# Two-layer graph network in raw Bass: masked multi-head attention with residual layer norm, then degree-normalised aggregation with residual layer norm

A Trainium2 kernel in raw Bass, reviewed for correctness before it was run.

## The reference

~~~python
import numpy as np
import jax
import jax.numpy as jnp
def _softmax(x, axis=-1):
    return jax.nn.softmax(x, axis=axis)
def _gelu(x):
    return jax.nn.gelu(x, approximate=True)
def _silu(x):
    return jax.nn.silu(x)
def _sigmoid(x):
    return jax.nn.sigmoid(x)
def _layernorm(x, axis=-1, eps=1e-05):
    m = jnp.mean(x, axis=axis, keepdims=True)
    v = jnp.var(x, axis=axis, keepdims=True)
    return (x - m) / jnp.sqrt(v + eps)
def _scatter_add(tgt, idx, src, axis=0):
    return tgt.at[idx].add(src)
def _segment_sum(src, seg, n):
    return jax.ops.segment_sum(src, seg, n)
kernel_name = 'mk_adj_resnorm_d2_adj_r2_9e34f1'
def setup_inputs(seed: int=0):
    np.random.seed(seed)
    _w = jnp.asarray
    def _rec_inputs():
        import jax
        import jax.numpy as jnp
        _gk = jax.random.key(seed)
        x = -0.0005207 + 1.001 * jax.random.normal(jax.random.fold_in(_gk, 1), (4096, 256), jnp.float32)
        _w = (1.0 + jnp.arange(4096, dtype=jnp.float32)) ** (-0.5)
        _w = _w / _w.mean()
        _pij = jnp.clip(0.00195312 * _w[:, None] * _w[None, :], 0.0, 1.0)
        _a = jax.random.uniform(jax.random.fold_in(_gk, 2), (4096, 4096)) < _pij
        _af = _a.astype(jnp.float32)
        adj = _af
        return (x, adj)
    x, adj = _rec_inputs()
    def _L0_gnn_setup():
        import jax, jax.numpy as jnp
        import numpy as np
        N = 2048
        INPUT_DIM = 256
        KEY_DIM = 64
        OUT_DIM = 256
        N_HEADS = 8
        IDENTITY_BIAS = 0.01
        MASK_VAL = 1e+16
        def _xavier(key, shape, gain=np.sqrt(2.0)):
            std = gain * np.sqrt(2.0 / (shape[-2] + shape[-1]))
            return jax.random.normal(key, shape, dtype=jnp.float32) * np.float32(std)
        key = jax.random.key(seed)
        kx, ka, kk, kq, kv, ko = jax.random.split(key, 6)
        node_matrix = jax.random.normal(kx, (N, INPUT_DIM), dtype=jnp.float32)
        adjacency_matrix = jax.random.bernoulli(ka, 0.01, (N, N)).astype(jnp.float32)
        Wks = _xavier(kk, (N_HEADS, INPUT_DIM, KEY_DIM))
        Wqs = _xavier(kq, (N_HEADS, INPUT_DIM, KEY_DIM))
        Wvs = _xavier(kv, (N_HEADS, INPUT_DIM, KEY_DIM))
        Wo = _xavier(ko, (N_HEADS, KEY_DIM, OUT_DIM))
        return {'node_matrix': node_matrix, 'adjacency_matrix': adjacency_matrix, 'Wks': Wks, 'Wqs': Wqs, 'Wvs': Wvs, 'Wo': Wo}
    _L0_gnn_all = _L0_gnn_setup()
    _L0_gnn_in = {k: v for k, v in _L0_gnn_all.items() if k in ('Wks', 'Wqs', 'Wvs', 'Wo')}
    del _L0_gnn_all
    def _L1_gnn_setup():
        import jax, jax.numpy as jnp
        import numpy as np
        N = 8192
        F_IN = 256
        F_OUT = 256
        key = jax.random.key(seed)
        k = jax.random.split(key, 6)
        h = jax.random.normal(k[0], (N, F_IN), dtype=jnp.float32)
        adj = jax.random.uniform(k[1], (N, N), dtype=jnp.float32)
        W_neigh = jax.random.normal(k[2], (F_OUT, F_IN), dtype=jnp.float32) * (1.0 / np.sqrt(F_IN))
        b_neigh = jax.random.normal(k[3], (F_OUT,), dtype=jnp.float32) * 0.01
        W_self = jax.random.normal(k[4], (F_OUT, F_IN), dtype=jnp.float32) * (1.0 / np.sqrt(F_IN))
        b_self = jax.random.normal(k[5], (F_OUT,), dtype=jnp.float32) * 0.01
        return {'h': h, 'adj': adj, 'W_neigh': W_neigh, 'b_neigh': b_neigh, 'W_self': W_self, 'b_self': b_self}
    _L1_gnn_all = _L1_gnn_setup()
    _L1_gnn_in = {k: v for k, v in _L1_gnn_all.items() if k in ('W_neigh', 'b_neigh', 'W_self', 'b_self')}
    del _L1_gnn_all
    return {'x': x, 'adj': adj, 'L0_gnn_Wks': _L0_gnn_in['Wks'], 'L0_gnn_Wqs': _L0_gnn_in['Wqs'], 'L0_gnn_Wvs': _L0_gnn_in['Wvs'], 'L0_gnn_Wo': _L0_gnn_in['Wo'], 'L1_gnn_W_neigh': _L1_gnn_in['W_neigh'], 'L1_gnn_b_neigh': _L1_gnn_in['b_neigh'], 'L1_gnn_W_self': _L1_gnn_in['W_self'], 'L1_gnn_b_self': _L1_gnn_in['b_self']}
def reference(x, adj, L0_gnn_Wks, L0_gnn_Wqs, L0_gnn_Wvs, L0_gnn_Wo, L1_gnn_W_neigh, L1_gnn_b_neigh, L1_gnn_W_self, L1_gnn_b_self):
    import jax
    import jax.numpy as jnp
    def _L0_gnn_ref(node_matrix, adjacency_matrix, Wks, Wqs, Wvs, Wo):
        import jax, jax.numpy as jnp
        import numpy as np
        N = 2048
        INPUT_DIM = 256
        KEY_DIM = 64
        OUT_DIM = 256
        N_HEADS = 8
        IDENTITY_BIAS = 0.01
        MASK_VAL = 1e+16
        def _xavier(key, shape, gain=np.sqrt(2.0)):
            std = gain * np.sqrt(2.0 / (shape[-2] + shape[-1]))
            return jax.random.normal(key, shape, dtype=jnp.float32) * np.float32(std)
        n = node_matrix.shape[0]
        kd = Wks.shape[-1]
        eye = jnp.eye(n, dtype=node_matrix.dtype)
        adj = jnp.maximum(adjacency_matrix, eye)
        q = jnp.einsum('nd,hdk->hnk', node_matrix, Wqs)
        k = jnp.einsum('nd,hdk->hnk', node_matrix, Wks)
        v = jnp.einsum('nd,hdk->hnk', node_matrix, Wvs)
        scores = jnp.einsum('hqk,hmk->hqm', q, k) * kd ** (-0.5)
        scores = scores + IDENTITY_BIAS * eye - MASK_VAL * (1.0 - adj)
        att = jax.nn.softmax(scores, axis=-1)
        return jnp.einsum('hqm,hmk,hko->qo', att, v, Wo)
    def _L1_gnn_ref(h, adj, W_neigh, b_neigh, W_self, b_self):
        import jax, jax.numpy as jnp
        import numpy as np
        N = 8192
        F_IN = 256
        F_OUT = 256
        deg = jnp.sum(adj, axis=1, keepdims=True) + 1e-05
        adj_norm = adj / deg
        h_neigh = adj_norm @ h
        out = h_neigh @ W_neigh.T + b_neigh + h @ W_self.T + b_self
        return jax.nn.relu(out)
    x = _layernorm(x + _L0_gnn_ref(x, adj, L0_gnn_Wks, L0_gnn_Wqs, L0_gnn_Wvs, L0_gnn_Wo), axis=-1)
    x = _layernorm(x + _L1_gnn_ref(x, adj, L1_gnn_W_neigh, L1_gnn_b_neigh, L1_gnn_W_self, L1_gnn_b_self), axis=-1)
    return x
_drawn_inputs = setup_inputs
def setup_inputs(seed=0):
    import zlib
    import numpy as np
    out = dict(_drawn_inputs(seed))
    spreads = {}
    factors = {'L1_gnn_b_neigh': 8.0, 'L1_gnn_b_self': 8.0}
    for name, (base, spread) in spreads.items():
        noise = np.random.default_rng([zlib.crc32(name.encode()), seed]).standard_normal(out[name].shape)
        drawn = base * np.exp(spread * noise) if base else spread * noise
        out[name] = jnp.asarray(drawn.astype(out[name].dtype))
    for name, factor in factors.items():
        out[name] = (out[name] * factor).astype(out[name].dtype)
    return out
~~~

## The kernel

A first version; none has passed the check yet.

The kernel runs both layers on one core with hand-written semaphores on five engines. Attention keeps K and V resident as fp16 high and low parts, and works one head ahead: scores and masking for the next head overlap exponentials, transposes and value products for the current one. `x + attention` goes through a DRAM scratch tensor, and the K, V, probability and mask buffers are then reused for the second layer. There, double-buffered adjacency rows are converted to fp16, transposed, multiplied with the split features, scaled by the inverse degree, projected and normalised.

~~~python
from contextlib import ExitStack
import concourse.bass as bass
from concourse import mybir
P = 128
CHUNK = 1024
SUB = 512
LN_EPS = 1e-5
DEG_EPS = 1e-5
MASK_VAL = 1e16
IDENTITY_BIAS = 0.01
LOWEST = -3.0e38
ALU = mybir.AluOpType
ACT = mybir.ActivationFunctionType
AX = mybir.AxisListType
F32 = mybir.dt.float32
F16 = mybir.dt.float16
def gnn_two_layers(nc, x, adj, Wks, Wqs, Wvs, Wo, W_neigh, b_neigh, W_self, b_self, out):
    N, D = x.shape
    H, _, KD = Wks.shape
    T = N // P
    DC = D // P
    NC = N // CHUNK
    NS = N // SUB
    BS = SUB // P
    SCALE = float(KD) ** -0.5
    HH = H // 2
    assert 2 * KD == P and D == 2 * P and NC == 4 and NS == 8 and H == 8
    scratch = nc.dram_tensor("x_plus_attention", [N, D], F32, kind="Internal").ap()
    with ExitStack() as ctx:
        def sb(name, shape, dt):
            return ctx.enter_context(nc.sbuf_tensor(name, shape, dt))
        def sem(name):
            return ctx.enter_context(nc.semaphore(name))
        kstack = sb("kstack", [P, H, N], F16)
        vstack = sb("vstack", [P, H, T, P], F16)
        prob = sb("prob", [P, 2, N], F32)
        mask = sb("mask", [P, 2, N], F32)
        probT = sb("probT", [P, 2, BS, 2, P], F16)
        q_hi = sb("q_hi", [P, H, P], F16)
        q_lo = sb("q_lo", [P, H, P], F16)
        wq = sb("wq", [P, DC, H, KD], F32)
        wreg = sb("wreg", [P, H, D], F32)
        x_tile = sb("x_tile", [P, D], F32)
        xT_tile = sb("xT_tile", [P, DC, P], F32)
        y_tile = sb("y_tile", [P, D], F32)
        head_parts = sb("head_parts", [P, 2, P], F32)
        head_out = sb("head_out", [P, P], F32)
        diag = sb("diag", [P, P], F32)
        diag_pos = sb("diag_pos", [P, P], F32)
        ident = sb("ident", [P, P], F32)
        not_ident = sb("not_ident", [P, P], F32)
        ident16 = sb("ident16", [P, P], F16)
        chunk_max = sb("chunk_max", [P, 2, NC], F32)
        neg_max = sb("neg_max", [P, 2], F32)
        chunk_sum = sb("chunk_sum", [P, 2, NC], F32)
        row_sum = sb("row_sum", [P, 1], F32)
        inv_sum = sb("inv_sum", [P, 1], F32)
        landing, addmask = mask[:, 0, :], mask[:, 1, :]
        x_all = prob[:, :, :].rearrange("p a n -> p (a n)").rearrange("p (t d) -> p t d", d=D)
        xT_all = mask
        wflat = wreg[:, :, :].rearrange("p h d -> p (h d)")
        wk = wflat[:, 0:DC * H * KD].rearrange("p (c h k) -> p c h k", c=DC, h=H)
        wv = wflat[:, DC * H * KD:2 * DC * H * KD].rearrange("p (c h k) -> p c h k", c=DC, h=H)
        kflat = kstack[:, :, :].rearrange("p h n -> p (h n)")
        vflat = vstack[:, :, :, :].rearrange("p h t k -> p (h t k)")
        h32 = kflat[:, 0:2 * T * D].bitcast(F32).rearrange("p (t d) -> p t d", d=D)
        self_term = kflat[:, 2 * T * D:4 * T * D].bitcast(F32).rearrange("p (t d) -> p t d", d=D)
        hsplit = vflat[:, 0:2 * T * D].rearrange("p (t s d) -> p t s d", t=T, s=2)
        adj16 = [vflat[:, 2 * T * D + i * N:2 * T * D + (i + 1) * N] for i in range(2)]
        adjT = [vflat[:, 2 * T * D + (2 + i) * N:2 * T * D + (3 + i) * N] for i in range(2)]
        pflat = prob[:, :, :].rearrange("p a n -> p (a n)")
        def carve(first, *shape):
            n = 1
            for s in shape:
                n *= s
            v = pflat[:, first:first + n]
            return v if len(shape) == 1 else v.rearrange("p (a b) -> p a b", a=shape[0])
        w_raw = [carve(0, 2, D), carve(512, 2, D)]
        wT = [carve(1024, DC, D), carve(1536, DC, D)]
        bias_bc = [carve(2048, D), carve(2304, D)]
        bias_sum = carve(2560, D)
        hT = carve(2816, DC, P)
        stats = carve(3072, T, 6)
        mean_var = carve(3264, T, 2)
        std_all = carve(3328, T)
        inv_std_all = carve(3360, T)
        agg_lo = [carve(3392 + i * D, D) for i in range(2)]
        h_neigh = [carve(3904 + i * D, D) for i in range(2)]
        hnT = [carve(4416 + i * D, DC, P) for i in range(2)]
        z = [carve(4928 + i * D, D) for i in range(2)]
        o_tile = [carve(5440 + i * D, D) for i in range(2)]
        deg = [carve(5952 + i, 1) for i in range(2)]
        inv_deg = [carve(5956 + i, 1) for i in range(2)]
        stats1 = [carve(5960 + 8 * i, 6) for i in range(2)]
        mean_var1 = [carve(5976 + 2 * i, 2) for i in range(2)]
        std1 = [carve(5980 + i, 1) for i in range(2)]
        inv_std1 = [carve(5984 + i, 1) for i in range(2)]
        eps_col = carve(5988, 1)
        deg_raw = [carve(5990 + i, 1) for i in range(2)]
        banks = ctx.enter_context(nc.psum_tensor("banks", [P, 8, 512], F32))
        score_ps = [banks[:, 2 * i:2 * i + 2, :] for i in range(2)]
        trans_ps = [banks[:, 4 + i, :] for i in range(2)]
        av_ps = banks[:, 6, 0:2 * P]
        misc_ps = banks[:, 7, :]
        x_loaded, wkv_loaded, wq_loaded, wo_loaded = (
            sem("x_loaded"), sem("wkv_loaded"), sem("wq_loaded"), sem("wo_loaded"))
        xtile_loaded, adj_loaded, y_stored = sem("xtile_loaded"), sem("adj_loaded"), sem("y_stored")
        const_ready, const_step = sem("const_ready"), sem("const_step")
        xT_filled, xT_emptied = sem("xT_filled"), sem("xT_emptied")
        kv_filled, kv_hi, kv_lo = sem("kv_filled"), sem("kv_hi"), sem("kv_lo")
        scores_ready, masked_ready, neg_max_ready = (
            sem("scores_ready"), sem("masked_ready"), sem("neg_max_ready"))
        exp_ready, transposed = sem("exp_ready"), sem("transposed")
        hi_ready, lo_ready, av_done = sem("hi_ready"), sem("lo_ready"), sem("av_done")
        parts_ready, head_ready, projected, y_added = (
            sem("parts_ready"), sem("head_ready"), sem("projected"), sem("y_added"))
        sum_ready, inv_ready = sem("sum_ready"), sem("inv_ready")
        xT_made, xT_ready = sem("xT_made"), sem("xT_ready")
        q_made, q_hi_ready, q_lo_ready = sem("q_made"), sem("q_hi_ready"), sem("q_lo_ready")
        pool_step, mask_ready = sem("pool_step"), sem("mask_ready")
        y_loaded, w1_loaded, adj1_loaded, out_stored = (
            sem("y_loaded"), sem("w1_loaded"), sem("adj1_loaded"), sem("out_stored"))
        stats_ready, mv_ready, std_ready, inv_std_ready, normed = (
            sem("stats_ready"), sem("mv_ready"), sem("std_ready"), sem("inv_std_ready"), sem("normed"))
        eps_ready, bias_ready = sem("eps_ready"), sem("bias_ready")
        h_hi_ready, h_lo_ready = sem("h_hi_ready"), sem("h_lo_ready")
        wT_made, wT_ready = sem("wT_made"), sem("wT_ready")
        hT_made, hT_ready, self_made, self_ready = (
            sem("hT_made"), sem("hT_ready"), sem("self_made"), sem("self_ready"))
        adj16_ready, adjT_made, adjT_by_act, adjT_by_dve = (
            sem("adj16_ready"), sem("adjT_made"), sem("adjT_by_act"), sem("adjT_by_dve"))
        agg_done, agg_lo_ready, deg_ready, inv_deg_ready, h_neigh_ready = (
            sem("agg_done"), sem("agg_lo_ready"), sem("deg_ready"), sem("inv_deg_ready"),
            sem("h_neigh_ready"))
        hnT_made, hnT_ready, lin_done, z_step = (
            sem("hnT_made"), sem("hnT_ready"), sem("lin_done"), sem("z_step"))
        std1_ready, out_ready = sem("std1_ready"), sem("out_ready")
        adj_rows = adj.rearrange("(t p) m -> t p m", p=P)
        x_rows = x.rearrange("(t p) d -> t p d", p=P)
        scratch_rows = scratch.rearrange("(t p) d -> t p d", p=P)
        out_rows = out.rearrange("(t p) d -> t p d", p=P)
        block = ctx.enter_context(nc.Block())
        @block.sync
        def _(sp):
            sp.dma_start(x_all, x.rearrange("(t p) d -> p t d", p=P)).then_inc(x_loaded, 16)
            for c in range(DC):
                sp.dma_start(wk[:, c], Wks[:, c * P:(c + 1) * P, :].rearrange("h p k -> p h k")
                             ).then_inc(wkv_loaded, 16)
                sp.dma_start(wv[:, c], Wvs[:, c * P:(c + 1) * P, :].rearrange("h p k -> p h k")
                             ).then_inc(wkv_loaded, 16)
                sp.dma_start(wq[:, c], Wqs[:, c * P:(c + 1) * P, :].rearrange("h p k -> p h k")
                             ).then_inc(wq_loaded, 16)
            sp.dma_start(x_tile[:, :], x_rows[0]).then_inc(xtile_loaded, 16)
            sp.wait_ge(kv_filled, H * NS + T)
            sp.dma_start(landing, adj_rows[0]).then_inc(adj_loaded, 16)
            for half in range(2):
                sp.dma_start(wreg[half * KD:(half + 1) * KD], Wo.rearrange("h k o -> k h o")
                             ).then_inc(wo_loaded, 16)
            with sp.Fori(0, T - 1) as t:
                sp.wait_ge(mask_ready, t * NC + NC)
                sp.dma_start(landing, adj_rows[t + 1]).then_inc(adj_loaded, 16)
                sp.wait_ge(y_added, t * H + 1)
                sp.dma_start(x_tile[:, :], x_rows[t + 1]).then_inc(xtile_loaded, 16)
                sp.wait_ge(y_added, t * H + H)
                sp.dma_start(scratch_rows[t], y_tile[:, :]).then_inc(y_stored, 16)
            sp.wait_ge(y_added, T * H)
            sp.dma_start(scratch_rows[T - 1], y_tile[:, :]).then_inc(y_stored, 16)
            sp.wait_ge(mask_ready, T * NC)
            sp.wait_ge(masked_ready, T * H * NC)
            for i in range(2):
                sp.dma_start(mask[:, i, :], adj_rows[i]).then_inc(adj1_loaded, 16)
            sp.wait_ge(av_done, T * H * NS)
            sp.wait_ge(y_stored, 16 * T)
            sp.dma_start(h32, scratch.rearrange("(t p) d -> p t d", p=P)).then_inc(y_loaded, 16)
            for i, (w, b) in enumerate(((W_self, b_self), (W_neigh, b_neigh))):
                sp.dma_start(w_raw[i], w.rearrange("(c p) f -> p c f", p=P)).then_inc(w1_loaded, 16)
                sp.dma_start(bias_bc[i], b.rearrange("(a f) -> a f", a=1).broadcast_to([P, D])
                             ).then_inc(w1_loaded, 16)
            with sp.Fori(0, T // 2 - 1) as t2:
                for i in range(2):
                    sp.wait_ge(adj16_ready, 2 * t2 + i + 1)
                    sp.dma_start(mask[:, i, :], adj_rows[2 * t2 + i + 2]).then_inc(adj1_loaded, 16)
                for i in range(2):
                    sp.wait_ge(out_ready, 2 * t2 + i + 1)
                    sp.dma_start(out_rows[2 * t2 + i], o_tile[i]).then_inc(out_stored, 16)
            for i in range(2):
                sp.wait_ge(out_ready, T - 2 + i + 1)
                sp.dma_start(out_rows[T - 2 + i], o_tile[i]).then_inc(out_stored, 16)
            sp.wait_ge(out_stored, 16 * T)
        @block.gpsimd
        def _(pool):
            pool.memset(ident[:, :], 0.0).then_inc(const_step, 1)
            pool.wait_ge(const_step, 1)
            pool.affine_select(out=ident[:, :], in_=ident[:, :], compare_op=ALU.not_equal, fill=1.0,
                               base=0, pattern=[[-1, P]], channel_multiplier=1).then_inc(const_step, 1)
            pool.wait_ge(const_step, 2)
            pool.tensor_scalar(not_ident[:, :], ident[:, :], -1.0, 1.0, ALU.mult, ALU.add
                               ).then_inc(const_ready, 1)
            pool.tensor_copy(ident16[:, :], ident[:, :]).then_inc(const_ready, 1)
            pool.wait_ge(const_ready, 2)
            POOL_STEPS = 6
            def prepare_mask(t):
                pool.wait_ge(const_ready, 2)
                pool.wait_ge(adj_loaded, 16 * t + 16)
                base = POOL_STEPS * t
                pool.tensor_scalar(landing, landing, -1.0, None, ALU.add).then_inc(pool_step, 1)
                pool.wait_ge(pool_step, base + 1)
                here = bass.ds(t * P, P)
                pool.tensor_copy(diag[:, :], mask[:, 0, here]).then_inc(pool_step, 1)
                pool.wait_ge(const_ready, 2)
                pool.wait_ge(pool_step, base + 2)
                pool.tensor_scalar(diag_pos[:, :], diag[:, :], 0.0, IDENTITY_BIAS / MASK_VAL,
                                   ALU.max, ALU.add).then_inc(pool_step, 1)
                pool.wait_ge(pool_step, base + 3)
                pool.tensor_tensor(diag_pos[:, :], diag_pos[:, :], ident[:, :], ALU.mult
                                   ).then_inc(pool_step, 1)
                pool.tensor_tensor(diag[:, :], diag[:, :], not_ident[:, :], ALU.mult
                                   ).then_inc(pool_step, 1)
                pool.wait_ge(const_ready, 2)
                pool.wait_ge(pool_step, base + 5)
                pool.tensor_tensor(mask[:, 0, here], diag[:, :], diag_pos[:, :], ALU.add
                                   ).then_inc(pool_step, 1)
                pool.wait_ge(pool_step, base + 6)
            def write_mask(c):
                cols = slice(c * CHUNK, (c + 1) * CHUNK)
                pool.tensor_scalar(addmask[:, cols], landing[:, cols], MASK_VAL, None, ALU.mult
                                   ).then_inc(mask_ready, 1)
            def sum_parts(g):
                pool.wait_ge(parts_ready, g + 1)
                pool.wait_ge(projected, g)
                pool.tensor_tensor(head_out[:, :], head_parts[:, 0, :], head_parts[:, 1, :], ALU.add
                                   ).then_inc(head_ready, 1)
            prepare_mask(0)
            for c in range(NC):
                write_mask(c)
            def tile(t, last):
                for h in range(H):
                    if h == 2 and not last:
                        prepare_mask(t + 1)
                    if h == 7 and not last:
                        for c in range(NC):
                            pool.wait_ge(const_ready, 2)
                            pool.wait_ge(masked_ready, t * H * NC + 7 * NC + c + 1)
                            write_mask(c)
                    if h >= 1:
                        sum_parts(t * H + h - 1)
                sum_parts(t * H + H - 1)
            with pool.Fori(0, T - 1) as t:
                tile(t, False)
            tile(T - 1, True)
        @block.tensor
        def _(pe):
            pe.wait_ge(const_ready, 2)
            pe.wait_ge(x_loaded, 16)
            for n in range(DC * T // BS):
                if n >= 8:
                    pe.wait_ge(xT_emptied, n - 7)
                for b in range(BS):
                    blk = n * BS + b
                    mm = pe.transpose(banks[:, n % 8, b * P:(b + 1) * P],
                                      x_all[:, blk % T, (blk // T) * P:(blk // T + 1) * P], ident[:, :])
                mm.then_inc(xT_filled, 1)
            pe.wait_ge(xT_emptied, DC * T // BS)
            pe.wait_ge(wkv_loaded, 16 * 2 * DC)
            n = 0
            for h in range(H):
                for m in range(NS):
                    if n >= 8:
                        pe.wait_ge(kv_lo, n - 7)
                    for half in range(2):
                        for c in range(DC):
                            mm = pe.matmul(banks[half * KD:(half + 1) * KD, n % 8, :], wk[:, c, h, :],
                                           xT_all[:, c, m * SUB:(m + 1) * SUB],
                                           start=(c == 0), stop=(c == DC - 1))
                    mm.then_inc(kv_filled, 1)
                    n += 1
            for t in range(T):
                pe.wait_ge(kv_lo, n - 7)
                for c in range(DC):
                    mm = pe.matmul(banks[:, n % 8, :], xT_all[:, c, t * P:(t + 1) * P],
                                   wv[:, c].rearrange("p h k -> p (h k)"),
                                   start=(c == 0), stop=(c == DC - 1))
                mm.then_inc(kv_filled, 1)
                n += 1
            pe.wait_ge(kv_lo, n)
            pe.wait_ge(wq_loaded, 16 * DC)
            pe.wait_ge(wo_loaded, 32)
            def make_xT(t):
                pe.wait_ge(xtile_loaded, 16 * t + 16)
                for c in range(DC):
                    mm = pe.transpose(misc_ps[:, c * P:(c + 1) * P], x_tile[:, c * P:(c + 1) * P],
                                      ident[:, :])
                mm.then_inc(xT_made, 1)
            def make_q(t, part):
                pe.wait_ge(xT_ready, t + 1)
                for j in range(HH):
                    for half in range(2):
                        for c in range(DC):
                            mm = pe.matmul(misc_ps[half * KD:(half + 1) * KD, j * P:(j + 1) * P],
                                           wq[:, c, part * HH + j, :], xT_tile[:, c, :],
                                           start=(c == 0), stop=(c == DC - 1), skip_group_check=True)
                mm.then_inc(q_made, 1)
            def scores(g, h, c, t):
                if c == 0 and h % HH == 0:
                    pe.wait_ge(q_lo_ready, 2 * t + h // HH + 1)
                if not (isinstance(g, int) and g == 0 and c < 2):
                    pe.wait_ge(masked_ready, g * NC + c - 1)
                for part, q in enumerate((q_hi, q_lo)):
                    for b in range(CHUNK // SUB):
                        mm = pe.matmul(score_ps[c % 2][:, b, :], q[:, h, :],
                                       kstack[:, h, c * CHUNK + b * SUB:c * CHUNK + (b + 1) * SUB],
                                       start=(part == 0), stop=(part == 1), skip_group_check=True)
                mm.then_inc(scores_ready, 1)
            def turn(g, h, s):
                if s % 2 == 0:
                    pe.wait_ge(exp_ready, g * NC + s // 2 + 1)
                for b in range(BS):
                    m = s * BS + b
                    mm = pe.transpose(trans_ps[s % 2][:, b * P:(b + 1) * P],
                                      prob[:, h % 2, m * P:(m + 1) * P], ident[:, :])
                mm.then_inc(transposed, 1)
            def values(g, h, s):
                pe.wait_ge(lo_ready, g * NS + s + 1)
                if s == 0 and h > 0:
                    pe.wait_ge(parts_ready, g)
                for b in range(BS):
                    m = s * BS + b
                    mm = pe.matmul(av_ps, vstack[:, h, m, :],
                                   probT[:, s % 2, b].rearrange("p s q -> p (s q)"),
                                   start=(m == 0), stop=(m == T - 1))
                mm.then_inc(av_done, 1)
            def project(g, h):
                pe.wait_ge(head_ready, g + 1)
                mm = pe.matmul(misc_ps[:, 0:D], head_out[:, :], wreg[:, h, :], start=True, stop=True)
                mm.then_inc(projected, 1)
            make_xT(0)
            make_q(0, 0)
            pe.wait_ge(q_lo_ready, 1)
            make_q(0, 1)
            for c in range(NC):
                scores(0, 0, c, 0)
            def tile(t, last):
                for h in range(H):
                    g = t * H + h
                    ahead = not (last and h == H - 1)
                    nh, nt = (h + 1, t) if h < H - 1 else (0, t + 1)
                    if ahead:
                        scores(g + 1, nh, 0, nt)
                    turn(g, h, 0)
                    if h > 0:
                        values(g - 1, h - 1, NS - 1)
                    if ahead:
                        scores(g + 1, nh, 1, nt)
                    turn(g, h, 1)
                    if ahead:
                        scores(g + 1, nh, 2, nt)
                    values(g, h, 0)
                    turn(g, h, 2)
                    values(g, h, 1)
                    turn(g, h, 3)
                    if ahead:
                        scores(g + 1, nh, 3, nt)
                    values(g, h, 2)
                    turn(g, h, 4)
                    if h > 0:
                        project(g - 1, h - 1)
                    values(g, h, 3)
                    turn(g, h, 5)
                    if h == 3 and not last:
                        pe.wait_ge(y_added, g)
                        make_xT(t + 1)
                    if h == 4 and not last:
                        pe.wait_ge(y_added, g)
                        make_q(t + 1, 0)
                    if h == 7 and not last:
                        pe.wait_ge(y_added, g)
                        make_q(t + 1, 1)
                    values(g, h, 4)
                    turn(g, h, 6)
                    values(g, h, 5)
                    turn(g, h, 7)
                    values(g, h, 6)
                    if h == 4 and not last:
                        pe.wait_ge(q_lo_ready, 2 * t + 3)
                    if h == 3 and not last:
                        pe.wait_ge(xT_ready, t + 2)
                values(t * H + H - 1, H - 1, NS - 1)
                if not last:
                    pe.wait_ge(q_lo_ready, 2 * t + 4)
                project(t * H + H - 1, H - 1)
            with pe.Fori(0, T - 1) as t:
                tile(t, False)
            tile(T - 1, True)
            pe.wait_ge(y_added, T * H)
            pe.wait_ge(w1_loaded, 64)
            for i in range(2):
                for c in range(DC):
                    for o in range(2):
                        mm = pe.transpose(banks[:, i, c * D + o * P:c * D + (o + 1) * P],
                                          w_raw[i][:, o, c * P:(c + 1) * P], ident[:, :])
                mm.then_inc(wT_made, 1)
            pe.wait_ge(wT_ready, 2)
            for t in range(T):
                pe.wait_ge(normed, t + 1)
                if t >= 1:
                    pe.wait_ge(hT_ready, t)
                for c in range(DC):
                    mm = pe.transpose(banks[:, 2, c * P:(c + 1) * P], h32[:, t, c * P:(c + 1) * P],
                                      ident[:, :])
                mm.then_inc(hT_made, 1)
                pe.wait_ge(hT_ready, t + 1)
                if t >= 1:
                    pe.wait_ge(self_ready, t)
                for c in range(DC):
                    mm = pe.matmul(banks[:, 3, 0:D], hT[:, c, :], wT[0][:, c, :],
                                   start=(c == 0), stop=(c == DC - 1))
                mm.then_inc(self_made, 1)
            def turn_adj(t, i, k):
                if k == 0:
                    pe.wait_ge(adj16_ready, t + 1)
                if not (isinstance(t, int) and t == 0):
                    pe.wait_ge(adjT_by_act if k % 2 == 0 else adjT_by_dve, 2 * t + k // 2 - 1)
                bank = banks[:, k, :].bitcast(F16)
                for b in range(8):
                    m = 8 * k + b
                    mm = pe.transpose(bank[:, b * P:(b + 1) * P], adj16[i][:, m * P:(m + 1) * P],
                                      ident16[:, :])
                mm.then_inc(adjT_made, 1)
            def aggregate(t, i, k):
                pe.wait_ge(adjT_by_act if k % 2 == 0 else adjT_by_dve, 2 * t + k // 2 + 1)
                for b in range(8):
                    m = 8 * k + b
                    mm = pe.matmul(banks[:, 4 + i, :], adjT[i][:, m * P:(m + 1) * P],
                                   hsplit[:, m].rearrange("p s d -> p (s d)"),
                                   start=(m == 0), stop=(m == T - 1))
                if k == 3:
                    mm.then_inc(agg_done, 1)
            def turn_neigh(t, i):
                pe.wait_ge(h_neigh_ready, t + 1)
                for c in range(DC):
                    mm = pe.transpose(banks[:, 6, c * P:(c + 1) * P], h_neigh[i][:, c * P:(c + 1) * P],
                                      ident[:, :])
                mm.then_inc(hnT_made, 1)
            def linear(t, i):
                pe.wait_ge(hnT_ready, t + 1)
                for c in range(DC):
                    mm = pe.matmul(banks[:, 7, 0:D], hnT[i][:, c, :], wT[1][:, c, :],
                                   start=(c == 0), stop=(c == DC - 1))
                mm.then_inc(lin_done, 1)
            pe.wait_ge(self_ready, T)
            pe.wait_ge(h_lo_ready, T)
            for k in range(4):
                turn_adj(0, 0, k)
            def pair(t2, last):
                for i in range(2):
                    t = 2 * t2 + i
                    for k in range(4):
                        if not (last and i == 1):
                            turn_adj(t + 1, 1 - i, k)
                        aggregate(t, i, k)
                    turn_neigh(t, i)
                    linear(t, i)
            with pe.Fori(0, T // 2 - 1) as t2:
                pair(t2, False)
            pair(T // 2 - 1, True)
        @block.scalar
        def _(act):
            for n in range(DC * T // BS):
                act.wait_ge(xT_filled, n + 1)
                blk = n * BS
                act.activation(xT_all[:, blk // T, (blk % T) * P:(blk % T + BS) * P], banks[:, n % 8, :],
                               ACT.Copy).then_inc(xT_emptied, 1)
            n = 0
            for h in range(H):
                for m in range(NS):
                    act.wait_ge(kv_filled, n + 1)
                    act.activation(kstack[:, h, m * SUB:(m + 1) * SUB], banks[:, n % 8, :], ACT.Copy
                                   ).then_inc(kv_hi, 1)
                    n += 1
            for t in range(T):
                act.wait_ge(kv_filled, n + 1)
                act.activation(vstack[:, :, t, 0:KD], banks[:, n % 8, :].rearrange("p (h k) -> p h k", h=H),
                               ACT.Copy).then_inc(kv_hi, 1)
                n += 1
            def copy_xT(t):
                act.wait_ge(xT_made, t + 1)
                act.activation(xT_tile[:, :, :].rearrange("p c q -> p (c q)"), misc_ps[:, 0:D], ACT.Copy
                               ).then_inc(xT_ready, 1)
            def high_q(t, part):
                act.wait_ge(q_made, 2 * t + part + 1)
                act.activation(q_hi[:, part * HH:(part + 1) * HH, :].rearrange("p h q -> p (h q)"), misc_ps,
                               ACT.Copy, scale=SCALE).then_inc(q_hi_ready, 1)
            def exps(g, h, c):
                if c == 0:
                    act.wait_ge(neg_max_ready, g + 1)
                cols = prob[:, h % 2, c * CHUNK:(c + 1) * CHUNK]
                act.activation(cols, cols, ACT.Exp, bias=neg_max[:, h % 2:h % 2 + 1],
                               accum_out=chunk_sum[:, h % 2, c:c + 1]).then_inc(exp_ready, 1)
            def high(g, s):
                act.wait_ge(transposed, g * NS + s + 1)
                act.activation(probT[:, s % 2, :, 0, :], trans_ps[s % 2].rearrange("p (b q) -> p b q", b=BS),
                               ACT.Copy).then_inc(hi_ready, 1)
            def take_parts(g, first):
                act.wait_ge(av_done, g * NS + NS)
                if not first:
                    act.wait_ge(head_ready, g)
                act.activation(head_parts[:, :, :].rearrange("p s q -> p (s q)"), av_ps, ACT.Copy
                               ).then_inc(parts_ready, 1)
            copy_xT(0)
            high_q(0, 0)
            high_q(0, 1)
            exps(0, 0, 0)
            def tile(t, last):
                for h in range(H):
                    g = t * H + h
                    exps(g, h, 1)
                    high(g, 0)
                    if h > 0:
                        take_parts(g - 1, False)
                    high(g, 1)
                    exps(g, h, 2)
                    high(g, 2)
                    high(g, 3)
                    exps(g, h, 3)
                    high(g, 4)
                    high(g, 5)
                    if h == 3 and not last:
                        copy_xT(t + 1)
                    if h == 4 and not last:
                        high_q(t + 1, 0)
                    if h == 7 and not last:
                        high_q(t + 1, 1)
                    if not (last and h == H - 1):
                        exps(g + 1, h + 1, 0)
                    high(g, 6)
                    high(g, 7)
                take_parts(t * H + H - 1, False)
            with act.Fori(0, T - 1) as t:
                tile(t, False)
            tile(T - 1, True)
            for i in range(2):
                act.wait_ge(wT_made, i + 1)
                act.activation(wT[i].rearrange("p c o -> p (c o)"), banks[:, i, :], ACT.Copy
                               ).then_inc(wT_ready, 1)
            act.wait_ge(eps_ready, 1)
            act.wait_ge(mv_ready, T)
            act.activation(std_all, mean_var[:, :, 1], ACT.Sqrt, bias=eps_col).then_inc(std_ready, 1)
            for t in range(T):
                act.wait_ge(normed, t + 1)
                act.activation(hsplit[:, t, 0, :], h32[:, t, :], ACT.Copy).then_inc(h_hi_ready, 1)
                act.wait_ge(hT_made, t + 1)
                if t >= 1:
                    act.wait_ge(self_made, t)
                act.activation(hT.rearrange("p c q -> p (c q)"), banks[:, 2, 0:D], ACT.Copy
                               ).then_inc(hT_ready, 1)
            def convert(t, i):
                act.wait_ge(adj1_loaded, 16 * t + 16)
                if not (isinstance(t, int) and t < 2):
                    act.wait_ge(adjT_made, 4 * t - 4)
                    act.wait_ge(inv_deg_ready, 2 * t - 2)
                act.activation(adj16[i], mask[:, i, :], ACT.Copy, accum_out=deg_raw[i]
                               ).then_inc(adj16_ready, 1)
            def empty_adj(t, i, k):
                act.wait_ge(adjT_made, 4 * t + k + 1)
                if not (isinstance(t, int) and t < 2):
                    act.wait_ge(agg_done, t - 1)
                act.activation(adjT[i][:, 8 * k * P:8 * (k + 1) * P], banks[:, k, :].bitcast(F16), ACT.Copy
                               ).then_inc(adjT_by_act, 1)
            def finish(t, i):
                act.wait_ge(agg_done, t + 1)
                act.wait_ge(inv_deg_ready, 2 * t + 2)
                act.activation(agg_lo[i], banks[:, 4 + i, D:2 * D], ACT.Copy, scale=inv_deg[i]
                               ).then_inc(agg_lo_ready, 1)
                act.wait_ge(hnT_made, t + 1)
                act.activation(hnT[i].rearrange("p c q -> p (c q)"), banks[:, 6, 0:D], ACT.Copy
                               ).then_inc(hnT_ready, 1)
                act.wait_ge(z_step, 4 * t + 4)
                act.activation(std1[i], mean_var1[i][:, 1:2], ACT.Sqrt, bias=eps_col).then_inc(std1_ready, 1)
            act.wait_ge(h_lo_ready, T)
            convert(0, 0)
            empty_adj(0, 0, 0)
            empty_adj(0, 0, 2)
            convert(1, 1)
            def pair(t2, last):
                for i in range(2):
                    t = 2 * t2 + i
                    if not (last and i == 1):
                        empty_adj(t + 1, 1 - i, 0)
                        empty_adj(t + 1, 1 - i, 2)
                    if not last:
                        convert(t + 2, i)
                    finish(t, i)
            with act.Fori(0, T // 2 - 1) as t2:
                pair(t2, False)
            pair(T // 2 - 1, True)
        @block.vector
        def _(dve):
            n = 0
            for h in range(H):
                for m in range(NS):
                    dve.wait_ge(kv_hi, n + 1)
                    low = kstack[KD:P, h, m * SUB:(m + 1) * SUB]
                    dve.tensor_tensor(low, banks[KD:P, n % 8, :], low, ALU.subtract).then_inc(kv_lo, 1)
                    n += 1
            for t in range(T):
                dve.wait_ge(kv_hi, n + 1)
                dve.tensor_tensor(vstack[:, :, t, KD:P], banks[:, n % 8, :].rearrange("p (h k) -> p h k", h=H),
                                  vstack[:, :, t, 0:KD], ALU.subtract).then_inc(kv_lo, 1)
                n += 1
            def low_q(t, part):
                dve.wait_ge(q_hi_ready, 2 * t + part + 1)
                heads = slice(part * HH, (part + 1) * HH)
                dve.scalar_tensor_tensor(out=q_lo[:, heads, :].rearrange("p h q -> p (h q)"), in0=misc_ps,
                                         scalar=SCALE, in1=q_hi[:, heads, :].rearrange("p h q -> p (h q)"),
                                         op0=ALU.mult, op1=ALU.subtract).then_inc(q_lo_ready, 1)
            def add_mask(g, h, c, t):
                dve.wait_ge(const_ready, 2)
                if h == 0:
                    dve.wait_ge(mask_ready, t * NC + c + 1)
                dve.wait_ge(scores_ready, g * NC + c + 1)
                cols = slice(c * CHUNK, (c + 1) * CHUNK)
                dve.tensor_tensor_reduce(prob[:, h % 2, cols],
                                         score_ps[c % 2].rearrange("p b n -> p (b n)"), addmask[:, cols],
                                         1.0, LOWEST, ALU.add, ALU.max,
                                         chunk_max[:, h % 2, c:c + 1]).then_inc(masked_ready, 1)
            def max_of_row(g, h):
                dve.wait_ge(masked_ready, g * NC + NC)
                dve.tensor_reduce(neg_max[:, h % 2:h % 2 + 1], chunk_max[:, h % 2, :], AX.X, ALU.max,
                                  negate=True).then_inc(neg_max_ready, 1)
            def low(g, s):
                dve.wait_ge(hi_ready, g * NS + s + 1)
                dve.tensor_tensor(probT[:, s % 2, :, 1, :], trans_ps[s % 2].rearrange("p (b q) -> p b q", b=BS),
                                  probT[:, s % 2, :, 0, :], ALU.subtract).then_inc(lo_ready, 1)
            def invert_sum(g, h):
                dve.wait_ge(exp_ready, g * NC + NC)
                dve.tensor_reduce(row_sum[:, :], chunk_sum[:, h % 2, :], AX.X, ALU.add).then_inc(sum_ready, 1)
                dve.wait_ge(sum_ready, g + 1)
                dve.reciprocal(inv_sum[:, :], row_sum[:, :]).then_inc(inv_ready, 1)
            def add_head(g, h, t):
                dve.wait_ge(projected, g + 1)
                dve.wait_ge(inv_ready, g + 1)
                if h == 0:
                    dve.wait_ge(y_stored, 16 * t)
                    dve.wait_ge(xtile_loaded, 16 * t + 16)
                else:
                    dve.wait_ge(y_added, g)
                dve.scalar_tensor_tensor(out=y_tile[:, :], in0=misc_ps[:, 0:D], scalar=inv_sum[:, 0:1],
                                         in1=x_tile[:, :] if h == 0 else y_tile[:, :],
                                         op0=ALU.mult, op1=ALU.add).then_inc(y_added, 1)
            low_q(0, 0)
            low_q(0, 1)
            for c in range(NC):
                add_mask(0, 0, c, 0)
            max_of_row(0, 0)
            def tile(t, last):
                for h in range(H):
                    g = t * H + h
                    ahead = not (last and h == H - 1)
                    nh, nt = (h + 1, t) if h < H - 1 else (0, t + 1)
                    if ahead:
                        add_mask(g + 1, nh, 0, nt)
                        add_mask(g + 1, nh, 1, nt)
                    low(g, 0)
                    low(g, 1)
                    low(g, 2)
                    if ahead:
                        add_mask(g + 1, nh, 2, nt)
                    low(g, 3)
                    if h > 0:
                        add_head(g - 1, h - 1, t)
                    low(g, 4)
                    if ahead:
                        add_mask(g + 1, nh, 3, nt)
                        max_of_row(g + 1, nh)
                    low(g, 5)
                    if h == 4 and not last:
                        low_q(t + 1, 0)
                    if h == 7 and not last:
                        low_q(t + 1, 1)
                    low(g, 6)
                    low(g, 7)
                    invert_sum(g, h)
                add_head(t * H + H - 1, H - 1, t)
            with dve.Fori(0, T - 1) as t:
                tile(t, False)
            tile(T - 1, True)
            dve.memset(eps_col, LN_EPS).then_inc(eps_ready, 1)
            dve.wait_ge(w1_loaded, 64)
            dve.tensor_tensor(bias_sum, bias_bc[0], bias_bc[1], ALU.add).then_inc(bias_ready, 1)
            dve.wait_ge(y_loaded, 16)
            for t in range(T):
                dve.bn_stats(stats[:, t, :], h32[:, t, :]).then_inc(stats_ready, 1)
                dve.wait_ge(stats_ready, t + 1)
                dve.bn_aggr(mean_var[:, t, :], stats[:, t, :]).then_inc(mv_ready, 1)
            dve.wait_ge(std_ready, 1)
            dve.reciprocal(inv_std_all, std_all).then_inc(inv_std_ready, 1)
            dve.wait_ge(inv_std_ready, 1)
            dve.wait_ge(mv_ready, T)
            for t in range(T):
                dve.tensor_scalar(h32[:, t, :], h32[:, t, :], mean_var[:, t, 0:1], inv_std_all[:, t:t + 1],
                                  ALU.subtract, ALU.mult).then_inc(normed, 1)
            dve.wait_ge(bias_ready, 1)
            for t in range(T):
                dve.wait_ge(h_hi_ready, t + 1)
                dve.tensor_tensor(hsplit[:, t, 1, :], h32[:, t, :], hsplit[:, t, 0, :], ALU.subtract
                                  ).then_inc(h_lo_ready, 1)
                dve.wait_ge(self_made, t + 1)
                dve.tensor_tensor(self_term[:, t, :], banks[:, 3, 0:D], bias_sum, ALU.add
                                  ).then_inc(self_ready, 1)
            def degree(t, i):
                dve.wait_ge(adj16_ready, t + 1)
                if not (isinstance(t, int) and t < 2):
                    dve.wait_ge(h_neigh_ready, t - 1)
                dve.tensor_scalar(deg[i], deg_raw[i], DEG_EPS, None, ALU.add).then_inc(inv_deg_ready, 1)
                dve.wait_ge(inv_deg_ready, 2 * t + 1)
                dve.reciprocal(inv_deg[i], deg[i]).then_inc(inv_deg_ready, 1)
            def empty_adj(t, i, k):
                dve.wait_ge(adjT_made, 4 * t + k + 1)
                if not (isinstance(t, int) and t < 2):
                    dve.wait_ge(agg_done, t - 1)
                dve.tensor_copy(adjT[i][:, 8 * k * P:8 * (k + 1) * P], banks[:, k, :].bitcast(F16)
                                ).then_inc(adjT_by_dve, 1)
            def finish(t, i, t2):
                dve.wait_ge(agg_lo_ready, t + 1)
                dve.scalar_tensor_tensor(out=h_neigh[i], in0=banks[:, 4 + i, 0:D], scalar=inv_deg[i],
                                         in1=agg_lo[i], op0=ALU.mult, op1=ALU.add).then_inc(h_neigh_ready, 1)
                dve.wait_ge(lin_done, t + 1)
                dve.tensor_tensor(z[i], banks[:, 7, 0:D], self_term[:, t, :], ALU.add).then_inc(z_step, 1)
                dve.wait_ge(z_step, 4 * t + 1)
                dve.scalar_tensor_tensor(out=z[i], in0=z[i], scalar=0.0, in1=h32[:, t, :],
                                         op0=ALU.max, op1=ALU.add).then_inc(z_step, 1)
                dve.wait_ge(z_step, 4 * t + 2)
                dve.bn_stats(stats1[i], z[i]).then_inc(z_step, 1)
                dve.wait_ge(const_ready, 2)
                dve.wait_ge(z_step, 4 * t + 3)
                dve.bn_aggr(mean_var1[i], stats1[i]).then_inc(z_step, 1)
                dve.wait_ge(std1_ready, t + 1)
                dve.reciprocal(inv_std1[i], std1[i]).then_inc(inv_std_ready, 1)
                dve.wait_ge(inv_std_ready, t + 2)
                dve.wait_ge(out_stored, 32 * t2)
                dve.tensor_scalar(o_tile[i], z[i], mean_var1[i][:, 0:1], inv_std1[i],
                                  ALU.subtract, ALU.mult).then_inc(out_ready, 1)
            degree(0, 0)
            empty_adj(0, 0, 1)
            empty_adj(0, 0, 3)
            def pair(t2, last):
                for i in range(2):
                    t = 2 * t2 + i
                    if not (last and i == 1):
                        degree(t + 1, 1 - i)
                        empty_adj(t + 1, 1 - i, 1)
                        empty_adj(t + 1, 1 - i, 3)
                    finish(t, i, t2)
            with dve.Fori(0, T // 2 - 1) as t2:
                pair(t2, False)
            pair(T // 2 - 1, True)
_INS = ['x', 'adj', 'L0_gnn_Wks', 'L0_gnn_Wqs', 'L0_gnn_Wvs', 'L0_gnn_Wo',
        'L1_gnn_W_neigh', 'L1_gnn_b_neigh', 'L1_gnn_W_self', 'L1_gnn_b_self']
_OUTS = [((4096, 256), 'float32')]
def kernel(**inputs):
    import numpy as _np
    import concourse.bacc as _bacc
    from concourse import mybir as _mybir
    from concourse.bass_utils import run_bass_kernel_spmd as _run
    nc = _bacc.Bacc("TRN2", target_bir_lowering=False, num_devices=1, dynamic_dma_scratch_size=1024)
    arrays, args = {}, []
    for name in _INS:
        a = _np.ascontiguousarray(inputs[name])
        arrays[f"in_{name}_dram"] = a
        args.append(nc.dram_tensor(f"in_{name}_dram", a.shape, _mybir.dt.from_np(a.dtype), kind="ExternalInput").ap())
    for i, (shape, dtype) in enumerate(_OUTS):
        dt = _mybir.dt.from_np(_np.dtype(dtype))
        args.append(nc.dram_tensor(f"out_{i}_dram", shape, dt, kind="ExternalOutput").ap())
    gnn_two_layers(nc, *args)
    r = _run(nc, [arrays], core_ids=[0])
    got = tuple(r.results[0][f"out_{i}_dram"] for i in range(len(_OUTS)))
    return got[0]
~~~

## The check

The check is the build for the chip, then a run in the instruction-level simulator with its race detector on. The run must end, and the outputs must be finite and agree with the reference within bounds. The ways it can end:

A. it passes
B. a data race: two accesses to the same memory (SBUF, PSUM or DRAM) that nothing orders, a PSUM bank conflict among them
C. a semaphore race: a wait that different increments can meet, or an increment or clear that is not ordered with a wait and can change what the wait sees
D. deadlock or hang: instructions wait on each other for ever, whether the build finds the cycle, the simulator stops, or the run times out
E. NaN or inf turns up in an output or on the way
F. wrong values: finite, but they differ from the reference by more than the check allows
G. a read of memory that was never written or still holds another tile's data, or an access out of bounds
H. the build refuses the kernel: no space, an operand or instruction that the hardware rules do not allow, or a check of the builder such as low-precision accumulation
I. the chip stops the program with an error

## The review, before the run

**Space.** The SBUF tensors add up to about 224,080 bytes per partition. That fits under 229,376 less the 1,024-byte DMA scratch. The `carve` offsets end at 5,992 of 8,192 floats without overlap, and PSUM is exactly eight banks. About 69 semaphores are used.

**Start-up.** `xT_emptied` n-7 and `kv_lo` n-7 guard the eight rotating banks. `kv_filled` reaches 64+32=96 before `landing` and `wreg` are overwritten. `wkv_loaded` 64, `wq_loaded` 32 and `wo_loaded` 32 are each awaited at their full totals.

**Attention, PSUM.**
- Scores: `masked_ready, g * NC + c - 1` is exactly chunk c-2 drained.
- `trans_ps`: `values(g, s-2)` precedes `turn(g, s)` on PE and waits on `lo_ready`.
- `av_ps`: guarded by `parts_ready, g`. For h=0 the closing `project` of the previous tile covers it through `head_ready`.
- `misc_ps`: `project(g)` follows `low(g,7)`, which follows `add_head(g-1)` on DVE. The x and q uses are fenced by `y_added, g`, `xT_ready, t + 2` and `q_lo_ready, 2 * t + 3` / `2 * t + 4`.

**Attention, SBUF.**
- `prob` parity is free when `scores_ready` for g+2 arrives, since those scores follow `turn(g,7)`.
- `chunk_sum`, `neg_max`, `head_parts`, `head_out` and `inv_sum` are ordered through the same chain.
- Pool's six steps match `POOL_STEPS`. `addmask` chunks are rewritten only after head 7 used them.
- `x_tile`, `landing` and `y_tile` each have one DMA in flight per semaphore.

Walking one head on PE, ACT, DVE and Pool finds no cycle. The extra `const_ready` waits are already satisfied.

**Hand-over.** SP waits for `mask_ready` 128, `masked_ready` 1024, `av_done` 2048 and `y_stored` 512 before reusing the big buffers.

**Second layer, compute side.**
- Bank waits `2 * t + k // 2 - 1` and `+ 1` are right for both evacuators.
- `adj16` is protected by `adjT_made, 4 * t - 4`, and `deg_raw` by `inv_deg_ready, 2 * t - 2`.
- `z_step` advances four per tile and its waits match. `out_stored, 32 * t2` is every store issued so far.

**Numerics.** The diagonal gives 1e-18 × 1e16 = 0.01, masked entries underflow to zero, and every row keeps its diagonal. The split products lose about 2^-22. A zero-degree row gives 0 × 1e5 = 0.

**Least trusted place: `adj1_loaded`.** SP issues two loads back to back:
`sp.dma_start(mask[:, i, :], adj_rows[i]).then_inc(adj1_loaded, 16)` for i = 0 and 1. Nothing separates them, and both raise the same semaphore.

ACT's `convert(0, 0)` waits `act.wait_ge(adj1_loaded, 16 * t + 16)`, which is 16, then reads `mask[:, 0, :]`. The value 16 can come from row 0, from row 1 finishing first, or from a mix such as 9 and 7 engine completions. The Trainium skill's "DMA: Bandwidth & Descriptors" says completion is not FIFO per issuing engine, and that two DMAs in flight need separate semaphores.

SP issues later DMAs without awaiting `adj1_loaded`.

The loop repeats the pattern. Row 2·t2+2 is issued after `adj16_ready` 2·t2+1, when row 2·t2+1 may still be in flight. `convert(2·t2+1)` then waits for 32·t2+32, which the newer load can help fill. Every other DMA semaphore here has one transfer outstanding or is awaited at its full total. One semaphore per `mask` slot would remove the ambiguity.

The same fault could be reported as a data race on `mask`. If the simulator treats one queue's DMAs as finishing in order, it would pass.

A 0.25, B 0.09, C 0.53, D 0.03, E 0.01, F 0.03, G 0.01, H 0.04, I 0.01

Forecast: C

## The result

The version failed with a semaphore race.

~~~text
SemaphoreRace: Activation (I-6078) waits for semaphore $137 adj1_loaded >= 48, which can be met by SP (I-130) (incremented it to 48) and also by SP (I-138) (incremented it to 64): on hardware the wait may pass after either.
~~~

## The repair

A later version passed the same check. Against the failing version:

~~~diff
--- before.py
+++ after.py
@@ -118,8 +118,9 @@
         xT_made, xT_ready = sem("xT_made"), sem("xT_ready")
         q_made, q_hi_ready, q_lo_ready = sem("q_made"), sem("q_hi_ready"), sem("q_lo_ready")
         pool_step, mask_ready = sem("pool_step"), sem("mask_ready")
-        y_loaded, w1_loaded, adj1_loaded, out_stored = (
-            sem("y_loaded"), sem("w1_loaded"), sem("adj1_loaded"), sem("out_stored"))
+        y_loaded, w1_loaded = sem("y_loaded"), sem("w1_loaded")
+        adj1_loaded = [sem(f"adj1_loaded_{i}") for i in range(2)]
+        out_stored = [sem(f"out_stored_{i}") for i in range(2)]
         stats_ready, mv_ready, std_ready, inv_std_ready, normed = (
             sem("stats_ready"), sem("mv_ready"), sem("std_ready"), sem("inv_std_ready"), sem("normed"))
         eps_ready, bias_ready = sem("eps_ready"), sem("bias_ready")
@@ -140,6 +141,9 @@
         scratch_rows = scratch.rearrange("(t p) d -> t p d", p=P)
         out_rows = out.rearrange("(t p) d -> t p d", p=P)
         block = ctx.enter_context(nc.Block())
+        def wait_apart(eng, semaphore, value):
+            eng.wait_ge(semaphore, value)
+            eng.nop(nofuse=True)
         @block.sync
         def _(sp):
             sp.dma_start(x_all, x.rearrange("(t p) d -> p t d", p=P)).then_inc(x_loaded, 16)
@@ -168,7 +172,7 @@
             sp.wait_ge(mask_ready, T * NC)
             sp.wait_ge(masked_ready, T * H * NC)
             for i in range(2):
-                sp.dma_start(mask[:, i, :], adj_rows[i]).then_inc(adj1_loaded, 16)
+                sp.dma_start(mask[:, i, :], adj_rows[i]).then_inc(adj1_loaded[i], 16)
             sp.wait_ge(av_done, T * H * NS)
             sp.wait_ge(y_stored, 16 * T)
             sp.dma_start(h32, scratch.rearrange("(t p) d -> p t d", p=P)).then_inc(y_loaded, 16)
@@ -179,14 +183,15 @@
             with sp.Fori(0, T // 2 - 1) as t2:
                 for i in range(2):
                     sp.wait_ge(adj16_ready, 2 * t2 + i + 1)
-                    sp.dma_start(mask[:, i, :], adj_rows[2 * t2 + i + 2]).then_inc(adj1_loaded, 16)
+                    sp.dma_start(mask[:, i, :], adj_rows[2 * t2 + i + 2]).then_inc(adj1_loaded[i], 16)
                 for i in range(2):
                     sp.wait_ge(out_ready, 2 * t2 + i + 1)
-                    sp.dma_start(out_rows[2 * t2 + i], o_tile[i]).then_inc(out_stored, 16)
+                    sp.dma_start(out_rows[2 * t2 + i], o_tile[i]).then_inc(out_stored[i], 16)
             for i in range(2):
                 sp.wait_ge(out_ready, T - 2 + i + 1)
-                sp.dma_start(out_rows[T - 2 + i], o_tile[i]).then_inc(out_stored, 16)
-            sp.wait_ge(out_stored, 16 * T)
+                sp.dma_start(out_rows[T - 2 + i], o_tile[i]).then_inc(out_stored[i], 16)
+            for i in range(2):
+                sp.wait_ge(out_stored[i], 16 * (T // 2))
         @block.gpsimd
         def _(pool):
             pool.memset(ident[:, :], 0.0).then_inc(const_step, 1)
@@ -200,15 +205,13 @@
             pool.wait_ge(const_ready, 2)
             POOL_STEPS = 6
             def prepare_mask(t):
-                pool.wait_ge(const_ready, 2)
-                pool.wait_ge(adj_loaded, 16 * t + 16)
+                wait_apart(pool, adj_loaded, 16 * t + 16)
                 base = POOL_STEPS * t
                 pool.tensor_scalar(landing, landing, -1.0, None, ALU.add).then_inc(pool_step, 1)
                 pool.wait_ge(pool_step, base + 1)
                 here = bass.ds(t * P, P)
                 pool.tensor_copy(diag[:, :], mask[:, 0, here]).then_inc(pool_step, 1)
-                pool.wait_ge(const_ready, 2)
-                pool.wait_ge(pool_step, base + 2)
+                wait_apart(pool, pool_step, base + 2)
                 pool.tensor_scalar(diag_pos[:, :], diag[:, :], 0.0, IDENTITY_BIAS / MASK_VAL,
                                    ALU.max, ALU.add).then_inc(pool_step, 1)
                 pool.wait_ge(pool_step, base + 3)
@@ -216,8 +219,7 @@
                                    ).then_inc(pool_step, 1)
                 pool.tensor_tensor(diag[:, :], diag[:, :], not_ident[:, :], ALU.mult
                                    ).then_inc(pool_step, 1)
-                pool.wait_ge(const_ready, 2)
-                pool.wait_ge(pool_step, base + 5)
+                wait_apart(pool, pool_step, base + 5)
                 pool.tensor_tensor(mask[:, 0, here], diag[:, :], diag_pos[:, :], ALU.add
                                    ).then_inc(pool_step, 1)
                 pool.wait_ge(pool_step, base + 6)
@@ -239,8 +241,7 @@
                         prepare_mask(t + 1)
                     if h == 7 and not last:
                         for c in range(NC):
-                            pool.wait_ge(const_ready, 2)
-                            pool.wait_ge(masked_ready, t * H * NC + 7 * NC + c + 1)
+                            wait_apart(pool, masked_ready, t * H * NC + 7 * NC + c + 1)
                             write_mask(c)
                     if h >= 1:
                         sum_parts(t * H + h - 1)
@@ -553,8 +554,8 @@
                     act.wait_ge(self_made, t)
                 act.activation(hT.rearrange("p c q -> p (c q)"), banks[:, 2, 0:D], ACT.Copy
                                ).then_inc(hT_ready, 1)
-            def convert(t, i):
-                act.wait_ge(adj1_loaded, 16 * t + 16)
+            def convert(t, i, t2):
+                act.wait_ge(adj1_loaded[i], 16 * t2 + 16)
                 if not (isinstance(t, int) and t < 2):
                     act.wait_ge(adjT_made, 4 * t - 4)
                     act.wait_ge(inv_deg_ready, 2 * t - 2)
@@ -577,10 +578,10 @@
                 act.wait_ge(z_step, 4 * t + 4)
                 act.activation(std1[i], mean_var1[i][:, 1:2], ACT.Sqrt, bias=eps_col).then_inc(std1_ready, 1)
             act.wait_ge(h_lo_ready, T)
-            convert(0, 0)
+            convert(0, 0, 0)
             empty_adj(0, 0, 0)
             empty_adj(0, 0, 2)
-            convert(1, 1)
+            convert(1, 1, 0)
             def pair(t2, last):
                 for i in range(2):
                     t = 2 * t2 + i
@@ -588,7 +589,7 @@
                         empty_adj(t + 1, 1 - i, 0)
                         empty_adj(t + 1, 1 - i, 2)
                     if not last:
-                        convert(t + 2, i)
+                        convert(t + 2, i, t2 + 1)
                     finish(t, i)
             with act.Fori(0, T // 2 - 1) as t2:
                 pair(t2, False)
@@ -614,10 +615,9 @@
                                          scalar=SCALE, in1=q_hi[:, heads, :].rearrange("p h q -> p (h q)"),
                                          op0=ALU.mult, op1=ALU.subtract).then_inc(q_lo_ready, 1)
             def add_mask(g, h, c, t):
-                dve.wait_ge(const_ready, 2)
                 if h == 0:
-                    dve.wait_ge(mask_ready, t * NC + c + 1)
-                dve.wait_ge(scores_ready, g * NC + c + 1)
+                    wait_apart(dve, mask_ready, t * NC + c + 1)
+                wait_apart(dve, scores_ready, g * NC + c + 1)
                 cols = slice(c * CHUNK, (c + 1) * CHUNK)
                 dve.tensor_tensor_reduce(prob[:, h % 2, cols],
                                          score_ps[c % 2].rearrange("p b n -> p (b n)"), addmask[:, cols],
@@ -731,13 +731,12 @@
                                          op0=ALU.max, op1=ALU.add).then_inc(z_step, 1)
                 dve.wait_ge(z_step, 4 * t + 2)
                 dve.bn_stats(stats1[i], z[i]).then_inc(z_step, 1)
-                dve.wait_ge(const_ready, 2)
-                dve.wait_ge(z_step, 4 * t + 3)
+                wait_apart(dve, z_step, 4 * t + 3)
                 dve.bn_aggr(mean_var1[i], stats1[i]).then_inc(z_step, 1)
                 dve.wait_ge(std1_ready, t + 1)
                 dve.reciprocal(inv_std1[i], std1[i]).then_inc(inv_std_ready, 1)
                 dve.wait_ge(inv_std_ready, t + 2)
-                dve.wait_ge(out_stored, 32 * t2)
+                dve.wait_ge(out_stored[i], 16 * t2)
                 dve.tensor_scalar(o_tile[i], z[i], mean_var1[i][:, 0:1], inv_std1[i],
                                   ALU.subtract, ALU.mult).then_inc(out_ready, 1)
             degree(0, 0)
~~~

## Which parts matter

Each of these was run through the same check:

- the repair without its part at lines 203 to 220 (from `pool.wait_ge(const_ready, 2)`) of the failing version: passed the check

## Why

`adj1_loaded` is one semaphore for two `mask` slots, and two loads that raise it can be in flight together.

The increments count out as follows. The two loads before the loop, `sp.dma_start(mask[:, i, :], adj_rows[i]).then_inc(adj1_loaded, 16)`, take it to 16 and 32. In the first trip of SP's last loop, row 2 (i = 0) takes it to 48 and row 3 (i = 1) to 64. These are the message's "incremented it to 48" and "incremented it to 64".

The waiter is `act.wait_ge(adj1_loaded, 16 * t + 16)` in `convert`. It asks for 48 when t = 2, which is `convert(t + 2, i)` in the first trip of ACT's `pair` loop with i = 0.

SP issues row 2 once `adj16_ready` reaches 1, after `convert(0, 0)`, and row 3 once it reaches 2, after `convert(1, 1)`. Nothing makes SP wait until row 2 has landed or been converted before it issues row 3. When ACT arrives at its wait, the semaphore has reached at least 32. It may stand at just 32, with 32 increments from the two transfers still on their way. Any sixteen of those satisfy the wait, for instance nine from row 2 and seven from row 3. `convert` would then read `mask[:, 0, :]` before row 2 is complete.

The pattern recurs every trip. `convert(2·t2+2)` waits for 32·t2+48 while rows 2·t2+2 and 2·t2+3 share the semaphore. The odd row's wait, 32·t2+64, is the full total issued by then. The next trip starts only after `out_ready` reaches 2·t2+2, which follows `convert(2·t2+3)` in ACT's program order.

The repair makes `adj1_loaded` a list with one semaphore per slot. SP's two load lines raise `adj1_loaded[i]`, and `convert` waits for `act.wait_ge(adj1_loaded[i], 16 * t2 + 16)`, with the extra argument at its calls. SP still reloads slot i only after `adj16_ready` shows that the slot's last row was converted, and that conversion had waited for its load. So each semaphore has at most one transfer outstanding, and only that transfer can supply the missing sixteen. This is a cure of the ordering; it does not merely quiet the checker.

The rest of the diff is apart from this fault. Restoring the old waits at lines 203 to 220 in `prepare_mask` still passed, so `wait_apart` there is not needed to pass the check. The other `wait_apart` uses, in the `write_mask` loop, `add_mask` and `finish`, do not touch `adj1_loaded`; removing them was not run.

The split of `out_stored` was not run alone either. By count the old form holds. At i = 0 the wait `32 * t2` is every store issued so far, at i = 1 the same engine has already passed that value, and SP's last wait is for the full total. The smallest repair by this reasoning is the `adj1_loaded` split alone, not run.

The evidence does not settle why the message names the wait for 48 and not the one for 16. Rows 0 and 1 are issued back to back and `convert(0, 0)` waits for 16, so the same argument seems to apply there. The checker may have seen both loads as finished before that wait. The split covers that pair too.

## On a chip

It can do harm on a chip: ACT may convert slot 0 while part of it still holds the earlier adjacency rows, giving a wrong `adj16` and a wrong degree with no error. This rests on the Trainium skill's "DMA: Bandwidth & Descriptors", which reports stale reads on trn2 when two transfers in flight shared one semaphore; this kernel was not run on a chip.

## The review in hindsight

The review named the right semaphore, the right mechanism and the right letter. The deciding step was to look past `16 * t + 16` to which loads could supply the sixteen: "The value 16 can come from row 0, from row 1 finishing first, or from a mix".

Its account of the loop picks a pair that does not recur. It says row 2·t2+2 is issued "when row 2·t2+1 may still be in flight". That cannot hold after the first trip. Later, `sp.wait_ge(out_ready, 2 * t2 + i + 1)` at the end of the previous trip already implies that row 2·t2+1 was converted, because ACT runs `convert(t + 2, i)` before `finish(t, i)`. The pair that can meet in every trip, and the one reported, is rows 2·t2+2 and 2·t2+3 against the even row's wait. Following both of SP's issues within one trip would have shown it.

"`out_stored, 32 * t2` is every store issued so far" is exact only for i = 0; for i = 1 this trip's first store may already be out. That is harmless, since the value was awaited just before.

## What to carry to other kernels

For every DMA semaphore, list the transfers that can be outstanding at any time before a wait on it passes. If the wait asks for less than the total that can have been issued by then, any of them that can still be in flight at the wait may help fill the count, even when all come from one engine, unless that value had already been awaited before the later ones were issued. Give each slot of a double buffer its own semaphore and reissue only after that slot's reader has waited on it and has finished reading the slot. Do the count within a single loop trip as well as across trips, since waits at the end of a trip may already separate neighbouring trips.
